# A change to a kernel

A Trainium2 kernel in raw Bass. Each change is traced through the code before it is run; then its result is given, and at the end why.

## The inputs

From the reference program:

~~~python
kernel_name = 'mk_adaln_attn_ffn_d1_seqx_r8_1ab20b'
~~~

The reference program's inputs, by name, type and shape:

~~~text
x: float32 [128, 32, 256]
itok_B_1_198: int32 [128]
itok_B_0_6: int32 [128]
L0_cond_weights: float32 [200, 32, 32]
L0_attn_W_qkv: float32 [768, 256]
L0_attn_W_out: float32 [256, 256]
L0_cond2_W: float32 [256, 256]
L0_cond2_A: float32 [8, 16, 256]
L0_cond2_Bm: float32 [8, 256, 16]
L0_cond2_scalings: float32 [8]
L0_ffn_w_gate: float32 [256, 1024]
L0_ffn_w_up: float32 [256, 1024]
L0_ffn_w_down: float32 [1024, 256]
~~~

## The kernel

This version passes the check below. Parts that the changes do not touch are left out, as marked.

~~~python
from contextlib import ExitStack
import concourse.bass as bass
from concourse import mybir
F32 = mybir.dt.float32
F32R = mybir.dt.float32r
BF16 = mybir.dt.bfloat16
I32 = mybir.dt.int32
U32 = mybir.dt.uint32
ALU = mybir.AluOpType
ACT = mybir.ActivationFunctionType
P = 128
ATTN_EPS = 1e-09
def adaln_attn_ffn(
    nc: bass.Bass,
    x_rows: bass.AP,
    x_cols: bass.AP,
    cond_idx: bass.AP,
    first_idx: bass.AP,
    adapter_idx: bass.AP,
    cond_w: bass.AP,
    w_qkv: bass.AP,
    w_out: bass.AP,
# ... lines 23 to 31 left out
):
    ROWS, T = x_rows.shape
    B = cond_idx.shape[0]
    C = ROWS // B
    NT = 512
    TILES = ROWS // NT
    KH = T // P
    GRP = NT // P
    BPG = P // C
    BPT = NT // C
    MEMB = w_gate.shape[1]
    QB = w_gate.shape[2] // P
    NB = QB * MEMB
    HEAD_SCALE = 16 ** -0.5
    assert KH == 2 and MEMB == 4 and QB == 2 and lora_b.shape[0] == P and B == P
    BANK = {"cond0": 0, "cond1": 1, "k0": 0, "q0": 1, "k1": 0, "q1": 1, "v0": 0, "v1": 1,
            "out0": 0, "out1": 1, "xa": 1, "ada0": 0, "ada1": 1}
    BANK_FIRST = {"cond0": 0, "cond1": 1, "k0": 2, "v0": 3, "q0": 4, "k1": 5, "v1": 6, "q1": 7,
                  "out0": 0, "out1": 1, "xa": 2, "ada0": 0, "ada1": 1}
    BANK_AHEAD = {"cond0": 0, "cond1": 1, "k0": 2, "q0": 4, "k1": 5, "q1": 3, "v0": 6, "v1": 7,
                  "out0": 0, "out1": 1, "xa": 1, "ada0": 0, "ada1": 1}
    BANK_NEXT = {"cond0": 0, "cond1": 1, "k0": 4, "q0": 5, "k1": 3, "q1": 4, "v0": 0, "v1": 1,
                 "out0": 0, "out1": 1, "xa": 1, "ada0": 0, "ada1": 1}
    def table(t):
        return {0: BANK_FIRST, AHEAD: BANK_AHEAD, NEXT: BANK_NEXT}.get(t, BANK)
    PHI = ["k0", "q0", "k1", "q1"]
    def is_first(t):
        return t == 0
    def halves(h):
        return slice(0, KH) if h is None else slice(h, h + 1)
    def through(h):
        return KH if h is None else h + 1
    def count(h):
        return KH if h is None else 1
    AHEAD, NEXT = 1, 2
    CUT = 2
    WIN = 0.375
    def columns(c):
        return slice(0, NT) if c is None else slice(NT // CUT * c, NT // CUT * (c + 1))
    ctx = ExitStack()
    with ctx:
        def sb(name, shape, dt=F32):
            return ctx.enter_context(nc.sbuf_tensor(name, shape, dt))
        def banks(name):
            return ctx.enter_context(nc.psum_tensor(name, [P, 2, NT], F32))
        def sem(name):
            return ctx.enter_context(nc.semaphore(name))
        cidx = sb("cidx", [P, 1], I32)
        aidx = sb("aidx", [P, B], I32)
        scalars = sb("scalars", [P, 3])
        lscale, lid, eps = (scalars[:, n:n + 1] for n in range(3))
        fidx = sb("fidx", [P, GRP + 1], I32)
        frow = sb("frow", [P, GRP], I32)
        sb("shelf", [P, 64])
        early = sb("early", [P, 2 * KH * 4 * T], F32R)
        qkv_hi, qkv_lo = (early[:, KH * 3 * T * n:KH * 3 * T * (n + 1)].rearrange("p (h n) -> p h n", h=KH) for n in range(2))
        wo_hi, wo_lo = (early[:, KH * T * n:KH * T * (n + 1)].rearrange("p (h n) -> p h n", h=KH) for n in (6, 7))
        wa_hi, wa_lo = (sb(f"wa_{s}", [P, KH, T], F32R) for s in ("hi", "lo"))
        la_hi, la_lo = (sb(f"la_{s}", [P, KH, P], F32R) for s in ("hi", "lo"))
        lb_hi, lb_lo = (sb(f"lb_{s}", [P, T], F32R) for s in ("hi", "lo"))
        gate_hi, gate_lo = (sb(f"gate_{s}", [P, KH, MEMB, QB * P], F32R) for s in ("hi", "lo"))
        up_hi, up_lo = (sb(f"up_{s}", [P, KH, MEMB, QB * P], F32R) for s in ("hi", "lo"))
        wd_hi, wd_lo = (sb(f"wd_{s}", [P, QB, MEMB, T], F32R) for s in ("hi", "lo"))
        hid = sb("hid", [P, QB, MEMB, NT])
        mag = sb("mag", [P, QB, MEMB, NT])
        sparse = sb("sparse", [P, 2, MEMB, NT], F32R)
        late = early[:, :].rearrange("p (s j n) -> p s j n", s=2, n=NT)
        def sparse_pair(i, m):
            own = late if (i, m) == (TILES - 1, 0) else sparse
            return own[:, 0], own[:, 1]
        raw_gate = hid[:, 0].rearrange("p j n -> p (j n)").rearrange("p (h j q) -> p h j q", h=KH, j=MEMB)
        raw_up = hid[:, 1].rearrange("p j n -> p (j n)").rearrange("p (h j q) -> p h j q", h=KH, j=MEMB)
        raw_s = mag[:, :].rearrange("p m j n -> p (m j n)")
        at = 0
        raws = []
        for n in (KH * 3 * T, KH * T, KH * T, KH * P, T):
            raws.append(raw_s[:, at:at + n])
            at += n
        raw_qkv, raw_wo, raw_wa, raw_la = (r.rearrange("p (h n) -> p h n", h=KH) for r in raws[:4])
        raw_lb = raws[4]
        y = sb("y", [P, KH, NT])
        raw_wd = [r.rearrange("p (j n) -> p j n", j=MEMB)
                  for r in (raw_s[:, at:at + MEMB * T], y[:].rearrange("p h n -> p (h n)"))]
        xrow = sb("xrow", [P, GRP, T])
        bdiag = sb("bdiag", [P, GRP, P])
        xcol = sb("xcol", [P, KH, NT])
        xc_hi, xc_lo = (sb(f"xc_{s}", [P, KH, NT], F32R) for s in ("hi", "lo"))
        x1_hi, x1_lo = xc_hi, xc_lo
        guess = sb("guess", [P, KH, NT])
# ... lines 121 to 124 left out
        xa = sb("xa", [P, NT])
        xa_hi, xa_lo = (sb(f"xa_{s}", [P, NT], F32R) for s in ("hi", "lo"))
        h2_hi, h2_lo = (sb(f"h2_{s}", [P, KH, NT], F32R) for s in ("hi", "lo"))
        silu = sb("silu", [P, 2, NT])
        def cond_split(t):
            if t in (AHEAD, NEXT):
                own = slice(KH * (t - AHEAD), KH * (t - AHEAD + 1))
                return sparse[:, 0, own], sparse[:, 1, own]
            return xc_hi, xc_lo
        def top(t):
            return tops[:, t % 2]
        def bottom(t):
            return bottoms[:, t % 2]
        def phi(t):
            return phi_ahead if t == AHEAD else phi_own
        def expo(t, s):
            return mag[:, 0, s] if t == AHEAD else mag[:, 1, s - 2] if t == NEXT and s >= 2 else guess[:, s % 2]
        def expo_pair(t, d):
            return mag[:, 0, 2 * d:2 * (d + 1)] if t == AHEAD else mag[:, 1, 0:2] if t == NEXT and d == 1 else guess[:]
        first_cond = silu[:, 0, 0:GRP * C].rearrange("p (g d) -> p g d", g=GRP)
        phi_ahead = sb("phi_ahead", [P, KH, 2, NT])
        beats = phi_ahead[:, 0].bitcast(BF16).rearrange("p a (b n) -> p a b n", n=NT)
        inner = sb("inner", [P, 2, NT], BF16)
        wins = sb("wins", [P, NT], BF16)
        carry = sb("carry", [P, NT])
        idle = sb("idle", [P, NT], BF16)
        lmask = sb("lmask", [P, B])
        gathered = y[:].rearrange("p h n -> p (h n)")[:, 0:C * C]
        xrow_ahead = x1[:].rearrange("p h n -> p (h n)").rearrange("p (g t) -> p g t", g=GRP)
        def rows(t):
            return xrow_ahead if t == AHEAD else xrow[:]
        w_sel = nc.dram_tensor("w_sel", (B, C * C), F32).ap()
        gate_ps, up_ps, down_ps, front_ps = (banks(f"{n}_ps") for n in ("gate", "up", "down", "front"))
        all_ps = [front_ps, gate_ps, up_ps, down_ps]
        def front_bank(t, name):
            n = table(t)[name]
            return all_ps[n // 2][:, n % 2]
        def front_banks(t, *names):
            a, b = table(t)[names[0]], table(t)[names[-1]]
            assert a // 2 == b // 2 and b - a == len(names) - 1
            return all_ps[a // 2][:, a % 2:b % 2 + 1]
        idle_ready = sem("idle_ready")
        idx_in = sem("idx_in")
        first_idx_in = sem("first_idx_in")
        first_rows_made = sem("first_rows_made")
        first_cond_in = sem("first_cond_in")
        first_bdiag_made = sem("first_bdiag_made")
        gather_in = sem("gather_in")
        gather_out, ahead_out = sem("gather_out"), sem("ahead_out")
        bdiag_zero = sem("bdiag_zero")
        tables_in = sem("tables_in")
        qkv_in, wproj_in, gate_in, up_in, wd_in = (sem(f"{n}_in") for n in ("qkv", "wproj", "gate", "up", "wd"))
        w_hi_ready = sem("w_hi_ready")
        w_ready = sem("w_ready")
        tables_ready = sem("tables_ready")
        mask_ready = sem("mask_ready")
        xrow_in, xrow_ahead_in, bdiag_in, xcol_in = (sem(f"{n}_in") for n in ("xrow", "xrow_ahead", "bdiag", "xcol"))
        cond_made, phi_in_made, v_made, out_made, xa_made, ada_made = (
            sem(f"{n}_made") for n in ("cond", "phi_in", "v", "out", "xa_product", "ada"))
        cond_freed, v_freed, x1_made, xa_freed, ada_freed = (
            sem(n) for n in ("cond_freed", "v_freed", "x1_made", "xa_freed", "ada_freed"))
        phi_parts = sem("phi_parts")
        phi_made = sem("phi_made")
        xc_hi_made, at_hi_made, x1_hi_made, xa_hi_made, h2_hi_made = (
            sem(f"{n}_hi_made") for n in ("xc", "at", "x1", "xa", "h2"))
        k_summed, kv_summed, bottom_made, top_made, slip_made, rough_made = (
            sem(n) for n in ("k_summed", "kv_summed", "bottom_made", "top_made", "slip_made", "rough_made"))
        ln_made, guess_made, at_made = sem("ln_made"), sem("guess_made"), sem("at_made")
        at_ready, x1_ready, xa_ready = sem("at_ready"), sem("x1_ready"), sem("xa_ready")
        gu_made = sem("gu_made")
        silu_made = sem("silu_made")
# ... lines 196 to 207 left out
        SPLITS = [
# ... lines 209 to 221 left out
        QKV_SPLIT, OUT_SPLIT, PROJ_SPLIT, GATE_UP_SPLIT, ALL_SPLIT = 2, 3, 6, (8, 10), len(SPLITS)
        def made(t, name):
            if name in PHI:
                return phi_in_made, 4 * t + PHI.index(name) + 1
            if name == "xa":
                return xa_made, t + 1
            return {"cond": cond_made, "v": v_made, "out": out_made, "ada": ada_made}[name[:-1]], KH * t + int(name[-1]) + 1
        def freed(t, name):
            if name in PHI:
                return phi_parts, 4 * t + PHI.index(name) + 1
            if name == "xa":
                return xa_freed, t + 1
            return {"cond": cond_freed, "v": v_freed, "out": x1_made, "ada": ada_freed}[name[:-1]], KH * t + int(name[-1]) + 1
        def rows_in(t):
            return (xrow_ahead_in, 16) if t == AHEAD else (xrow_in, 16 * (t if t > AHEAD else t + 1))
        block = ctx.enter_context(nc.Block())
        @block.sync
        def _(sp):
# ... lines 240 to 243 left out
            def load_xrow(t):
                if t > AHEAD:
                    sp.wait_ge(*made(0 if t == NEXT else t - 1, "cond1"))
                sp.dma_start(rows(t), xrow_v[t]).then_inc(rows_in(t)[0], 16)
            def load_bdiag(t):
                sp.wait_ge(*made(t - 1, "cond1"))
                for j in range(BPG):
                    sp.dma_start(bdiag[C * j:C * (j + 1), :, C * j:C * (j + 1)], wsel_v[t, j]).then_inc(bdiag_in, 16)
            def load_xcol(t):
                if not is_first(t):
                    sp.wait_ge(*freed(t - 1, "out1"))
                sp.dma_start(xcol[:], xcol_v[t]).then_inc(xcol_in, 16)
            def store_x1(t):
                sp.wait_ge(*freed(t, "out1"))
                sp.dma_start(y_v[t], x1[:]).then_inc(x1_stored, 16)
            sp.dma_start(fidx[:], first_idx).then_inc(first_idx_in, 16)
            load_xrow(0)
            sp.dma_start(cidx[:], cond_idx).then_inc(idx_in, 16)
            sp.wait_ge(first_cond_in, 16 * GRP)
            sp.dma_start(raw_wo, w_out.rearrange("(h p) n -> p h n", p=P)).then_inc(wproj_in, 16)
            load_xrow(1)
# ... lines 265 to 296 left out
        def _(pool):
            nc.gpsimd.memset(bdiag[:], 0.0).then_inc(bdiag_zero, 1)
            pool.wait_ge(first_rows_made, 1)
            for grp in range(GRP):
                nc.gpsimd.indirect_dma_start(
                    out=first_cond[:, grp], out_offset=None, in_=cond_w.rearrange("s (c d) -> (s c) d", d=C),
                    in_offset=bass.IndirectOffsetOnAxis(ap=frow[:, grp:grp + 1].bitcast(U32), axis=0),
                ).then_inc(first_cond_in, 16)
            pool.wait_ge(idx_in, 16)
            nc.gpsimd.indirect_dma_start(
                out=gathered, out_offset=None, in_=cond_w,
                in_offset=bass.IndirectOffsetOnAxis(ap=cidx[:, 0:1].bitcast(U32), axis=0)).then_inc(gather_in, 16)
            nc.gpsimd.memset(eps[:], ATTN_EPS).then_inc(tables_ready, 1)
            nc.gpsimd.memset(carry[:], 1.0).then_inc(tables_ready, 1)
            pool.wait_ge(tables_ready, 2)
            nc.gpsimd.memset(carry[:].rearrange("p (b l) -> p b l", l=C)[:, :, 0:1], 0.0).then_inc(tables_ready, 1)
            y_v = y_cols.rearrange("(h p) (n r) -> n p h r", p=P, r=NT)
            def add_to_x1(i):
                pool.wait_ge(x1_stored, 16 * (i + 1))
                pool.wait_ge(y_made, KH * (i + 1))
                nc.gpsimd.dma_start(y_v[i], y[:], accum_op=ALU.add).then_inc(y_stored, 16)
            add_to_x1(0)
            for i in range(1, TILES - 1):
                add_to_x1(i)
        @block.tensor
        def _(pe):
            def split_product(ps, terms, start=True, stop=True):
                for n, (w_hi, w_lo, v_hi, v_lo) in enumerate(terms):
                    nc.tensor.matmul(ps, w_hi, v_lo, start=start and n == 0, stop=False)
                    nc.tensor.matmul(ps, w_lo, v_hi, start=False, stop=False)
                    last = nc.tensor.matmul(ps, w_hi, v_hi, start=False, stop=stop and n == len(terms) - 1)
                return last
            def keep_warm(ps, n, emptied=None):
                pe.wait_ge(idle_ready, 1)
                if emptied is not None:
                    pe.wait_ge(*emptied)
                for _ in range(n):
                    nc.tensor.matmul(ps, idle[:, 0:P], idle[:], start=True, stop=True)
            def cond(t):
                pe.wait_ge(*rows_in(t))
                if is_first(t):
                    pe.wait_ge(first_bdiag_made, BPG)
                else:
                    pe.wait_ge(bdiag_in, 16 * BPG * t)
                for h in range(KH):
                    if not is_first(t):
                        pe.wait_ge(*(freed(t - 1, f"cond{h}") if t <= NEXT else freed(t - 2, f"ada{h}")))
                    for g in range(GRP):
                        last = nc.tensor.matmul(front_bank(t, f"cond{h}")[:, P * g:P * (g + 1)],
                                                rows(t)[:, g, P * h:P * (h + 1)], bdiag[:, g, :], start=True, stop=True)
                    last.then_inc(cond_made, 1)
            BANK_BEFORE = {"k0": "cond0", "q0": "cond1", "k1": "k0", "q1": "q0", "v0": "k1", "v1": "q1"}
            BANK_BEFORE_AHEAD = {"k0": "k0", "q0": "q0", "k1": "k1", "q1": "v0", "v0": "v1", "v1": "q1"}
            BANK_BEFORE_NEXT = {"k0": (AHEAD, "q0"), "q0": (AHEAD, "k1"), "k1": (AHEAD, "q1"), "q1": (NEXT, "k0"),
                                "v0": (0, "ada0"), "v1": (0, "ada1")}
            def project(t, name):
                col = T * "qkv".index(name[0]) + P * int(name[1])
                if is_first(t):
                    if name == "k0":
                        pe.wait_ge(w_ready, QKV_SPLIT)
                elif t == AHEAD:
                    pe.wait_ge(*freed(t - 1, BANK_BEFORE_AHEAD[name]))
                elif t == NEXT:
                    pe.wait_ge(*freed(*BANK_BEFORE_NEXT[name]))
                else:
                    pe.wait_ge(*freed(t, BANK_BEFORE[name]))
                for k in range(KH):
                    if name == "k0":
                        pe.wait_ge(*freed(t, f"cond{k}"))
                    hi, lo = cond_split(t)
                    last = split_product(front_bank(t, name), [
                        (qkv_hi[:, k, col:col + P], qkv_lo[:, k, col:col + P], hi[:, k], lo[:, k])],
                        start=k == 0, stop=k == KH - 1)
                last.then_inc(made(t, name)[0], 1)
            def out_proj(t):
                if is_first(t):
                    pe.wait_ge(w_ready, OUT_SPLIT)
                for k in range(KH):
                    pe.wait_ge(at_ready, KH * t + k + 1)
                    for h in range(KH):
                        if k == 0 and t == 0:
                            pe.wait_ge(*freed(NEXT, f"cond{h}"))
                        elif k == 0 and t == TILES - 1:
                            pe.wait_ge(*freed(t - 1, f"ada{h}"))
                        elif k == 0:
                            pe.wait_ge(*freed(t + 1, f"v{h}"))
                        last = split_product(front_bank(t, f"out{h}"), [
                            (wo_hi[:, k, P * h:P * (h + 1)], wo_lo[:, k, P * h:P * (h + 1)], xc_hi[:, k], xc_lo[:, k])],
                            start=k == 0, stop=k == KH - 1)
                        if k == KH - 1:
                            last.then_inc(out_made, 1)
            def lora_in(t):
                if is_first(t):
                    pe.wait_ge(w_ready, PROJ_SPLIT)
                    pe.wait_ge(*freed(t + 1, "k0"))
                for k in range(KH):
                    pe.wait_ge(x1_ready, KH * t + k + 1)
                    last = split_product(front_bank(t, "xa"), [(la_hi[:, k], la_lo[:, k], x1_hi[:, k], x1_lo[:, k])],
                                         start=k == 0, stop=k == KH - 1)
                last.then_inc(xa_made, 1)
            def adapted(t):
                def from_x1(h):
                    cols = slice(P * h, P * (h + 1))
                    split_product(front_bank(t, f"ada{h}"), [
                        (wa_hi[:, k, cols], wa_lo[:, k, cols], x1_hi[:, k], x1_lo[:, k]) for k in range(KH)], stop=False)
                def from_adapter(h):
                    cols = slice(P * h, P * (h + 1))
                    split_product(front_bank(t, f"ada{h}"), [(lb_hi[:, cols], lb_lo[:, cols], xa_hi[:], xa_lo[:])],
                                  start=False).then_inc(ada_made, 1)
                from_x1(0)
                if is_first(t):
                    from_x1(1)
                pe.wait_ge(xa_ready, t + 1)
                from_adapter(0)
                if not is_first(t):
                    from_x1(1)
                from_adapter(1)
            def gate_up(i, b):
                m, j = divmod(b, MEMB)
                cols = slice(P * m, P * (m + 1))
                if is_first(i) and b == 0:
                    pe.wait_ge(*freed(NEXT, "q1"))
                if is_first(i) and j == 0:
                    pe.wait_ge(w_ready, GATE_UP_SPLIT[m])
                def gate(ks):
                    return split_product(gate_ps[:, b % 2], [
                        (gate_hi[:, k, j, cols], gate_lo[:, k, j, cols], h2_hi[:, k], h2_lo[:, k])
                        for k in ks], start=ks[0] == 0, stop=ks[-1] == KH - 1)
                def up(ks):
                    return split_product(up_ps[:, b % 2], [
                        (up_hi[:, k, j, cols], up_lo[:, k, j, cols], h2_hi[:, k], h2_lo[:, k])
                        for k in ks], start=ks[0] == 0, stop=ks[-1] == KH - 1)
                if b == 0:
                    pe.wait_ge(*freed(i, "ada0"))
                if not (is_first(i) and b < 2):
                    pe.wait_ge(silu_made, NB * i + b - 1)
# ... lines 433 to 438 left out
                if b == 0:
                    up([0])
                    pe.wait_ge(*freed(i, "ada1"))
                    gate([1]).then_inc(gu_made, 1)
                    up([1]).then_inc(gu_made, 1)
                else:
                    up([0, 1]).then_inc(gu_made, 1)
            def down(i, m):
                if is_first(i) and m == 0:
                    pe.wait_ge(w_ready, ALL_SPLIT)
                    pe.wait_ge(*freed(AHEAD, "v1"))
                if m == 0 and not is_first(i) and i < TILES - 1:
                    pe.wait_ge(y_made, KH * i)
                bank = front_ps if i == TILES - 1 else down_ps
                for j in range(MEMB):
                    pe.wait_ge(sparse_ready, NB * i + MEMB * m + j + 1)
                    for h in range(KH):
                        last = member(i, m, h, j, bank, start=(m == 0 and j == 0), stop=(m == QB - 1 and j == MEMB - 1))
                    last.then_inc(down_made, 1)
            def member(i, m, h, j, bank, start, stop, c=None):
                out = slice(P * h, P * (h + 1))
                sparse_hi, sparse_lo = sparse_pair(i, m)
                return split_product(bank[:, h, columns(c)], [
                    (wd_hi[:, m, j, out], wd_lo[:, m, j, out], sparse_hi[:, j, columns(c)], sparse_lo[:, j, columns(c)])],
                    start=start, stop=stop)
            def last_down(i, c):
                if c == 1:
                    pe.wait_ge(y_made, KH * i)
                bank = down_ps if c == 1 else front_ps
                for a in range(2):
                    pe.wait_ge(sparse_ready, NB * i + MEMB * (QB - 1 + c) + 2 * (a + 1))
                    for h in range(KH):
                        for j in (2 * a, 2 * a + 1):
                            last = member(i, QB - 1, h, j, bank, start=c == 1 and j == 0, stop=j == MEMB - 1, c=c)
                        if a == 1:
                            last.then_inc(down_made, 1)
            def step_1():
                cond(3)
# ... lines 477 to 587 left out
            def head():
                keep_warm(front_bank(0, "cond0"), 30)
                cond(0)
                project(0, "k0")
                project(0, "v0")
                project(0, "q0")
                project(0, "k1")
                project(0, "v1")
                cond(1)
                project(0, "q1")
                project(1, "k0")
                project(1, "q0")
                cond(2)
                project(1, "k1")
                project(1, "q1")
# ... lines 603 to 611 left out
                project(2, "v0")
                project(2, "v1")
                gate_up(0, 0)
                gate_up(0, 1)
                gate_up(0, 2)
                gate_up(0, 3)
                gate_up(0, 4)
                out_proj(1)
                gate_up(0, 5)
                gate_up(0, 6)
                lora_in(1)
                gate_up(0, 7)
                adapted(1)
                gate_up(1, 0)
            head()
            step_1()
            step_2()
            step_3()
            for i in range(4, TILES - 2):
                step(i)
            late_step(TILES - 2)
            last_step()
        @block.scalar
        def _(act):
            def exp_ln_set():
                nc.scalar.preload_act_table_set("natural_log_exp_and_others")
            def silu_set():
                nc.scalar.preload_act_table_set("silu_and_others")
            def split_weight(n):
                raw, hi, _, arrived, count = SPLITS[n]
                act.wait_ge(arrived, count)
                nc.scalar.copy(hi, raw).then_inc(w_hi_ready, 1)
            def cond_hi(t):
                for h in range(KH):
                    act.wait_ge(*made(t, f"cond{h}"))
                    if t > NEXT and h == 0:
                        act.wait_ge(*made(t - 2, "ada1"))
                    nc.scalar.copy(cond_split(t)[0][:, h], front_bank(t, f"cond{h}")).then_inc(xc_hi_made, 1)
            def phi_terms(t, s):
                ps = front_bank(t, PHI[s])
                act.wait_ge(*made(t, PHI[s]))
                if s >= 2 and t not in (AHEAD, NEXT):
                    act.wait_ge(phi_made, 4 * t + s - 1)
                if s == 0 and t > NEXT:
                    act.wait_ge(at_made, KH * t)
                    act.wait_ge(top_made, KH * t)
                if s == 0 and t == NEXT:
                    act.wait_ge(at_made, KH)
                if s == 2 and t == NEXT:
                    act.wait_ge(w_ready, PROJ_SPLIT)
                if t == AHEAD:
                    act.wait_ge(w_ready, OUT_SPLIT if s == PHI.index("q1") else QKV_SPLIT)
                nc.scalar.activation(expo(t, s), ps, ACT.Exp)
                nc.scalar.activation(phi(t)[:, s // 2, s % 2], ps, ACT.Relu).then_inc(phi_parts, 1)
            def first_bdiag():
                act.wait_ge(bdiag_zero, 1)
                act.wait_ge(first_cond_in, 16 * GRP)
                for j in range(BPG // 2, BPG):
                    own = slice(C * j, C * (j + 1))
                    nc.scalar.copy(bdiag[own, :, own], first_cond[own]).then_inc(first_bdiag_made, 1)
            def guess_inverse(t, d=None):
                part = halves(d)
                if is_first(t):
                    act.wait_ge(tables_ready, 3)
                act.wait_ge(bottom_made, KH * t + through(d))
                act.wait_ge(phi_made, 4 * (t + 1) if t != AHEAD else 4 * NEXT + 2)
                nc.scalar.activation(guess[:, part], bottom(t)[:, part], ACT.Ln, bias=eps[:]).then_inc(ln_made, count(d))
                act.wait_ge(ln_made, KH * t + through(d))
                nc.scalar.activation(guess[:, part], guess[:, part], ACT.Exp, scale=-1.0).then_inc(guess_made, count(d))
            def attn_hi(t, d):
                act.wait_ge(at_made, KH * t + d + 1)
                if is_first(t):
                    act.wait_ge(*made(t, "q1"))
                elif NEXT <= t < TILES - 1:
                    act.wait_ge(*made(t + 1, "v1"))
                else:
                    act.wait_ge(*made(t - 1, "ada1"))
                nc.scalar.copy(xc_hi[:, d], top(t)[:, d]).then_inc(at_hi_made, 1)
            def x1_hi_part(t, h):
                act.wait_ge(*freed(t, f"out{h}"))
                nc.scalar.copy(x1_hi[:, h], x1[:, h]).then_inc(x1_hi_made, 1)
            def xa_hi_part(t):
                act.wait_ge(*freed(t, "xa"))
                nc.scalar.copy(xa_hi[:], xa[:]).then_inc(xa_hi_made, 1)
            def h2_hi_part(t, h):
                act.wait_ge(*made(t, f"ada{h}"))
                if not is_first(t):
                    act.wait_ge(gu_made, 2 * NB * t)
                nc.scalar.copy(h2_hi[:, h], front_bank(t, f"ada{h}")).then_inc(h2_hi_made, 1)
            def silu_gate(i, b):
                act.wait_ge(gu_made, 2 * (NB * i + b) + 1)
                if not (is_first(i) and b < 2):
                    act.wait_ge(hid_made, NB * i + b - 1)
                nc.scalar.activation(silu[:, b % 2], gate_ps[:, b % 2], ACT.Silu).then_inc(silu_made, 1)
            def magnitude(i, b):
                m, j = divmod(b, MEMB)
                act.wait_ge(hid_made, NB * i + b + 1)
                if is_first(i) and b < MEMB + 2:
                    act.wait_ge(phi_made, 4 * AHEAD + b // 2 * 2 + 2 if b < MEMB else 4 * (NEXT + 1))
                if is_first(i) and b >= MEMB + 2:
                    act.wait_ge(w_ready, ALL_SPLIT - 1)
                nc.scalar.activation(mag[:, m, j], hid[:, m, j], ACT.Abs).then_inc(mag_made, 1)
            def sparse_hi_part(i, m, a, c=None):
                pair = slice(2 * a, 2 * (a + 1))
                act.wait_ge(sparse_made, NB * i + MEMB * (m + (c or 0)) + 2 * (a + 1))
                if is_first(i) and m == 0:
                    act.wait_ge(*made(AHEAD + a, "v1"))
                elif (i, m) == (TILES - 1, 0):
                    act.wait_ge(*made(i, "out1"))
                elif i == TILES - 1:
                    act.wait_ge(down_made, NB * i)
                else:
                    act.wait_ge(down_made, NB * i + MEMB * (m - 1) + 2 * (a + 1))
                sparse_hi = sparse_pair(i, m)[0]
                nc.scalar.copy(sparse_hi[:, pair, columns(c)], hid[:, m, pair, columns(c)]).then_inc(sparse_hi_made, 1)
            def down_out(i):
                act.wait_ge(down_made, NB * (i + 1))
                if not is_first(i):
                    act.wait_ge(y_stored, 16 * i)
                for h in range(KH):
                    nc.scalar.copy(y[:, h], down_ps[:, h]).then_inc(y_made, 1)
            def step_1():
                cond_hi(3)
# ... lines 735 to 1008 left out
                x1_hi_part(1, 0)
                x1_hi_part(1, 1)
                magnitude(0, 4)
                silu_gate(0, 5)
                silu_gate(0, 6)
                split_weight(11)
                xa_hi_part(1)
                magnitude(0, 5)
                magnitude(0, 6)
                h2_hi_part(1, 0)
                sparse_hi_part(0, 0, 0)
                silu_gate(0, 7)
                h2_hi_part(1, 1)
                sparse_hi_part(0, 0, 1)
            head()
            step_1()
            step_2()
            step_3()
            for i in range(4, TILES - 2):
                step(i)
            late_step(TILES - 2)
            last_step()
        @block.vector
        def _(dve):
            def f32(ap):
                return ap.bitcast(F32)
            def split_weight(n):
                raw, hi, lo, _, _ = SPLITS[n]
                dve.wait_ge(w_hi_ready, n + 1)
                nc.vector.tensor_tensor(lo, raw, f32(hi), ALU.subtract).then_inc(w_ready, 1)
            def cond_lo(t, h=None):
                part = halves(h)
                dve.wait_ge(xc_hi_made, KH * t + through(h))
                names = [f"cond{n}" for n in range(KH)][part]
                hi, lo = cond_split(t)
                nc.vector.tensor_tensor(lo[:, part], front_banks(t, *names), f32(hi[:, part]),
                                        ALU.subtract).then_inc(cond_freed, count(h))
            def phi_sum(t, s):
                dve.wait_ge(phi_parts, 4 * t + s + 1)
                own = phi(t)[:, s // 2, s % 2]
                nc.vector.scalar_tensor_tensor(own, expo(t, s), 1.0, own, ALU.min, ALU.add).then_inc(phi_made, 1)
            def phi_sums(t, d):
                dve.wait_ge(phi_parts, 4 * t + 2 * (d + 1))
                own = phi(t)[:, d]
                nc.vector.scalar_tensor_tensor(own, expo_pair(t, d), 1.0, own, ALU.min, ALU.add).then_inc(phi_made, 2)
            def k_scan(t, d):
                if is_first(t):
                    dve.wait_ge(tables_ready, 3)
                dve.wait_ge(phi_made, 4 * t + 2 * d + 1)
                nc.vector.tensor_tensor_scan(bottom(t)[:, d], carry[:], phi(t)[:, d, 0], 0.0,
                                             ALU.mult, ALU.add).then_inc(k_summed, 1)
            def kv_product(t, h=None):
                part = halves(h)
                dve.wait_ge(phi_made, 4 * t + 2 * through(h) - 1)
                names = [f"v{n}" for n in range(KH)][part]
                for name in names:
                    dve.wait_ge(*made(t, name))
                nc.vector.tensor_tensor(top(t)[:, part], phi(t)[:, part, 0], front_banks(t, *names),
                                        ALU.mult).then_inc(v_freed, count(h))
            def kv_scan(t, d):
                dve.wait_ge(*freed(t, f"v{d}"))
                nc.vector.tensor_tensor_scan(top(t)[:, d], carry[:], top(t)[:, d], 0.0,
                                             ALU.mult, ALU.add).then_inc(kv_summed, 1)
            def ratio_terms(t, h=None):
                part = halves(h)
                dve.wait_ge(phi_made, 4 * t + 2 * through(h))
                dve.wait_ge(k_summed, KH * t + through(h))
                nc.vector.tensor_tensor(bottom(t)[:, part], phi(t)[:, part, 1], bottom(t)[:, part],
                                        ALU.mult).then_inc(bottom_made, count(h))
                dve.wait_ge(kv_summed, KH * t + through(h))
                nc.vector.tensor_tensor(top(t)[:, part], phi(t)[:, part, 1], top(t)[:, part],
                                        ALU.mult).then_inc(top_made, count(h))
            def ratio(t, h=None):
                part = halves(h)
                dve.wait_ge(guess_made, KH * t + through(h))
                nc.vector.scalar_tensor_tensor(bottom(t)[:, part], bottom(t)[:, part], ATTN_EPS, guess[:, part],
                                               ALU.add, ALU.mult).then_inc(slip_made, count(h))
                dve.wait_ge(top_made, KH * t + through(h))
                nc.vector.tensor_tensor(top(t)[:, part], top(t)[:, part], guess[:, part],
                                        ALU.mult).then_inc(rough_made, count(h))
                dve.wait_ge(slip_made, KH * t + through(h))
                dve.wait_ge(rough_made, KH * t + through(h))
                nc.vector.scalar_tensor_tensor(top(t)[:, part], bottom(t)[:, part], 2.0, top(t)[:, part],
                                               ALU.subtract, ALU.mult).then_inc(at_made, count(h))
            def attn_lo(t, h=None):
                part = halves(h)
                dve.wait_ge(at_hi_made, KH * t + through(h))
                nc.vector.tensor_tensor(xc_lo[:, part], top(t)[:, part], f32(xc_hi[:, part]),
                                        ALU.subtract).then_inc(at_ready, count(h))
            def residual(t, h=None):
                part = halves(h)
                dve.wait_ge(xcol_in, 16 * (t + 1))
                if not is_first(t):
                    dve.wait_ge(x1_stored, 16 * t)
                names = [f"out{n}" for n in range(KH)][part]
                for name in names:
                    dve.wait_ge(*made(t, name))
                nc.vector.scalar_tensor_tensor(x1[:, part], front_banks(t, *names), -HEAD_SCALE, xcol[:, part],
                                               ALU.mult, ALU.add).then_inc(x1_made, count(h))
            def x1_lo_part(t, h=None):
                part = halves(h)
                dve.wait_ge(x1_hi_made, KH * t + through(h))
                nc.vector.tensor_tensor(x1_lo[:, part], x1[:, part], f32(x1_hi[:, part]),
                                        ALU.subtract).then_inc(x1_ready, count(h))
            def mask_lora(t):
                if is_first(t):
                    dve.wait_ge(mask_ready, 1)
                dve.wait_ge(*made(t, "xa"))
                own = lmask[:, bass.ds(t * BPT, BPT)].unsqueeze(2).to_broadcast([P, BPT, C])
                nc.vector.tensor_tensor(xa[:].rearrange("p (b l) -> p b l", l=C),
                                        front_bank(t, "xa").rearrange("p (b l) -> p b l", l=C),
                                        own, ALU.mult).then_inc(xa_freed, 1)
            def xa_lo_part(t):
                dve.wait_ge(xa_hi_made, t + 1)
                nc.vector.tensor_tensor(xa_lo[:], xa[:], f32(xa_hi[:]), ALU.subtract).then_inc(xa_ready, 1)
            def h2_lo_part(t, h=None):
                part = halves(h)
                dve.wait_ge(h2_hi_made, KH * t + through(h))
                names = [f"ada{n}" for n in range(KH)][part]
                nc.vector.tensor_tensor(h2_lo[:, part], front_banks(t, *names), f32(h2_hi[:, part]),
                                        ALU.subtract).then_inc(ada_freed, count(h))
            def hidden(i, b):
                m, j = divmod(b, MEMB)
                if not is_first(i) and j % 2 == 0:
                    dve.wait_ge(sparse_ready, NB * (i - 1) + MEMB * m + j + 2)
                if is_first(i) and j == 0:
                    dve.wait_ge(w_ready, GATE_UP_SPLIT[1] - 1 + m)
                dve.wait_ge(silu_made, NB * i + b + 1)
                dve.wait_ge(gu_made, 2 * (NB * i + b) + 2)
                nc.vector.tensor_tensor(hid[:, m, j], silu[:, b % 2], up_ps[:, b % 2], ALU.mult).then_inc(hid_made, 1)
            SEL = 8
            def select_base(i, m, c):
                return SEL * (QB * i + m + (c or 0))
            def select_compare(i, m, c=None):
                dve.wait_ge(mag_made, NB * i + MEMB * (m + 1))
                if not c and not (is_first(i) and m == 0):
                    dve.wait_ge(sparse_made, NB * i + MEMB * m)
                cols = columns(c)
                pairs = mag[:, m].rearrange("p (a b) n -> p a b n", b=2)
                nc.vector.tensor_tensor(inner[:, :, cols], pairs[:, :, 0, cols], pairs[:, :, 1, cols],
                                        ALU.is_ge).then_inc(sel_step, 1)
                nc.vector.tensor_tensor(beats[:, 0, :, cols], mag[:, m, 0:2, cols], mag[:, m, 2:4, cols],
                                        ALU.is_ge).then_inc(sel_step, 1)
                nc.vector.tensor_tensor(beats[:, 1, :, cols], mag[:, m, 0:2, cols], mag[:, m, 3:1:-1, cols],
                                        ALU.is_ge).then_inc(sel_step, 1)
            def select_count(i, m, c=None):
                base = select_base(i, m, c)
                cols = columns(c)
                dve.wait_ge(sel_step, base + 3)
                nc.vector.tensor_tensor(beats[:, 0, :, cols], beats[:, 0, :, cols], beats[:, 1, :, cols],
                                        ALU.add).then_inc(sel_step, 1)
                dve.wait_ge(sel_step, base + 4)
                nc.vector.tensor_tensor(wins[:, cols], beats[:, 0, 0, cols], beats[:, 0, 1, cols],
                                        ALU.add).then_inc(sel_step, 1)
                dve.wait_ge(sel_step, base + 5)
                nc.vector.tensor_scalar(wins[:, cols], wins[:, cols], WIN, None, ALU.mult).then_inc(sel_step, 1)
            def select_rank(i, m, c=None):
                cols = columns(c)
                both = wins[:, cols].unsqueeze(1).to_broadcast([P, 2, cols.stop - cols.start])
                dve.wait_ge(sel_step, select_base(i, m, c) + 6)
                nc.vector.tensor_tensor(beats[:, 0, :, cols], both, inner[:, :, cols], ALU.add).then_inc(sel_step, 1)
                nc.vector.tensor_tensor(beats[:, 1, :, cols], both, inner[:, :, cols], ALU.subtract).then_inc(sel_step, 1)
            def select_keep(i, m, c=None):
                cols = columns(c)
                dve.wait_ge(sel_step, select_base(i, m, c) + 8)
                for j, (rank, bound, op) in enumerate([
                        (beats[:, 0, 0, cols], 1.25, ALU.is_ge), (beats[:, 1, 0, cols], 0.25, ALU.is_ge),
                        (beats[:, 1, 1, cols], 0.25, ALU.is_le), (beats[:, 0, 1, cols], 1.25, ALU.is_le)]):
                    nc.vector.scalar_tensor_tensor(hid[:, m, j, cols], rank, bound, hid[:, m, j, cols],
                                                   op, ALU.mult).then_inc(sparse_made, 1)
            def sparse_lo_part(i, m, a, c=None):
                pair, cols = slice(2 * a, 2 * (a + 1)), columns(c)
                dve.wait_ge(sparse_hi_made, 2 * (QB * i + m + (c or 0)) + a + 1)
                sparse_hi, sparse_lo = sparse_pair(i, m)
                nc.vector.tensor_tensor(sparse_lo[:, pair, cols], hid[:, m, pair, cols],
                                        f32(sparse_hi[:, pair, cols]), ALU.subtract).then_inc(sparse_ready, 2)
# ... lines 1185 to 1414 left out
            def idle_operand():
                nc.vector.memset(idle[:], 0.0).then_inc(idle_ready, 1)
            def first_rows():
                dve.wait_ge(first_idx_in, 16)
                nc.vector.scalar_tensor_tensor(frow[:], fidx[:, 0:GRP], float(C), fidx[:, GRP:].to_broadcast([P, GRP]),
                                               ALU.mult, ALU.add).then_inc(first_rows_made, 1)
            def first_bdiag():
                dve.wait_ge(bdiag_zero, 1)
                dve.wait_ge(first_cond_in, 16 * GRP)
                for j in range(BPG // 2):
                    own = slice(C * j, C * (j + 1))
                    nc.vector.tensor_copy(bdiag[own, :, own], first_cond[own]).then_inc(first_bdiag_made, 1)
            def adapter_masks():
                dve.wait_ge(tables_in, 48)
                nc.vector.tensor_scalar(lmask[:], aidx[:], lid[:], lscale[:], ALU.is_equal,
                                        ALU.mult).then_inc(mask_ready, 1)
# ... lines 1431 to 1519 left out
def kernel(**inputs):
# ... lines 1521 to 1525 left out
    B, C, T = x.shape
    rows = x.reshape(B * C, T)
    NA, RANK, _ = g["L0_cond2_A"].shape
    S = g["L0_cond_weights"].shape[0]
    GATE = g["L0_ffn_w_gate"].shape
    def members(w):
        return w.reshape(GATE[0], GATE[1] // 4, 4).transpose(0, 2, 1)
    arrays = {
# ... lines 1534 to 1536 left out
        "first_idx": _np.concatenate(
            [_np.repeat(g["itok_B_1_198"][:512 // C].reshape(-1, 128 // C).T, C, axis=0),
             _np.tile(_np.arange(C, dtype=_np.int32), 128 // C).reshape(128, 1)], axis=1),
# ... lines 1540 to 1554 left out
    args = [nc.dram_tensor(k, v.shape, mybir.dt.from_np(v.dtype), kind="ExternalInput").ap()
            for k, v in arrays.items()]
    args.append(nc.dram_tensor("out_y", (T, B * C), F32, kind="ExternalOutput").ap())
# ... lines 1558 to 1561 left out
~~~

## The check

Each version is built for the chip and then run in the instruction-level simulator with its race detector on. The run must end, and the outputs must be finite and agree with the reference within bounds. A version can fail by a data race, a semaphore race, a deadlock, NaN or inf, wrong values, a read of memory that it has not written, or a refusal by the build. The simulator fills memory that was never written with NaN and refuses most reads of bytes that still belong to an earlier tile.

## Change 1, to the kernel above

~~~diff
--- before.py
+++ after.py
@@ -65,6 +65,7 @@
         return KH if h is None else 1
     AHEAD, NEXT = 1, 2
     CUT = 2
+    ROW_TILES, HALF = 2, P // 2
     WIN = 0.375
     def columns(c):
         return slice(0, NT) if c is None else slice(NT // CUT * c, NT // CUT * (c + 1))
@@ -159,6 +160,12 @@
         def front_bank(t, name):
             n = table(t)[name]
             return all_ps[n // 2][:, n % 2]
+        def cond_ps(t, h):
+            both = front_banks(t, "cond0", "cond1")
+            return (both if h is None else both[:, :, NT // KH * h:NT // KH * (h + 1)]).rearrange(
+                "p a (m d) -> p a m d", d=HALF)
+        def by_rows(v, h):
+            return v[:, halves(h)].rearrange("p h n -> p (h n)").rearrange("p (m a d) -> p a m d", a=ROW_TILES, d=HALF)
         def front_banks(t, *names):
             a, b = table(t)[names[0]], table(t)[names[-1]]
             assert a // 2 == b // 2 and b - a == len(names) - 1
@@ -338,13 +345,18 @@
                     pe.wait_ge(first_bdiag_made, BPG)
                 else:
                     pe.wait_ge(bdiag_in, 16 * BPG * t)
+                if not is_first(t):
+                    for h in range(KH):
+                        pe.wait_ge(*(freed(t - 1, f"cond{h}") if t <= NEXT else freed(t - 2, f"ada{h}")))
                 for h in range(KH):
-                    if not is_first(t):
-                        pe.wait_ge(*(freed(t - 1, f"cond{h}") if t <= NEXT else freed(t - 2, f"ada{h}")))
                     for g in range(GRP):
-                        last = nc.tensor.matmul(front_bank(t, f"cond{h}")[:, P * g:P * (g + 1)],
-                                                rows(t)[:, g, P * h:P * (h + 1)], bdiag[:, g, :], start=True, stop=True)
-                    last.then_inc(cond_made, 1)
+                        for a in range(ROW_TILES):
+                            own = slice(HALF * a, HALF * (a + 1))
+                            at = NT // KH * h + HALF * g
+                            last = nc.tensor.matmul(front_bank(t, f"cond{a}")[:, at:at + HALF],
+                                                    rows(t)[own, g, P * h:P * (h + 1)], bdiag[own, g, own],
+                                                    start=True, stop=True)
+                last.then_inc(cond_made, KH)
             BANK_BEFORE = {"k0": "cond0", "q0": "cond1", "k1": "k0", "q1": "q0", "v0": "k1", "v1": "q1"}
             BANK_BEFORE_AHEAD = {"k0": "k0", "q0": "q0", "k1": "k1", "q1": "v0", "v0": "v1", "v1": "q1"}
             BANK_BEFORE_NEXT = {"k0": (AHEAD, "q0"), "q0": (AHEAD, "k1"), "k1": (AHEAD, "q1"), "q1": (NEXT, "k0"),
@@ -642,11 +654,11 @@
                 act.wait_ge(arrived, count)
                 nc.scalar.copy(hi, raw).then_inc(w_hi_ready, 1)
             def cond_hi(t):
+                act.wait_ge(*made(t, "cond1"))
+                if t > NEXT:
+                    act.wait_ge(*made(t - 2, "ada1"))
                 for h in range(KH):
-                    act.wait_ge(*made(t, f"cond{h}"))
-                    if t > NEXT and h == 0:
-                        act.wait_ge(*made(t - 2, "ada1"))
-                    nc.scalar.copy(cond_split(t)[0][:, h], front_bank(t, f"cond{h}")).then_inc(xc_hi_made, 1)
+                    nc.scalar.copy(by_rows(cond_split(t)[0], h), cond_ps(t, h)).then_inc(xc_hi_made, 1)
             def phi_terms(t, s):
                 ps = front_bank(t, PHI[s])
                 act.wait_ge(*made(t, PHI[s]))
@@ -1039,9 +1051,8 @@
             def cond_lo(t, h=None):
                 part = halves(h)
                 dve.wait_ge(xc_hi_made, KH * t + through(h))
-                names = [f"cond{n}" for n in range(KH)][part]
                 hi, lo = cond_split(t)
-                nc.vector.tensor_tensor(lo[:, part], front_banks(t, *names), f32(hi[:, part]),
+                nc.vector.tensor_tensor(by_rows(lo, h), cond_ps(t, h), f32(by_rows(hi, h)),
                                         ALU.subtract).then_inc(cond_freed, count(h))
             def phi_sum(t, s):
                 dve.wait_ge(phi_parts, 4 * t + s + 1)
~~~

### Trace

1. The hunks, in order.
- Constants: `ROW_TILES, HALF = 2, P // 2` give 2 and 64.
- Helpers: `cond_ps(t, h)` views the two cond banks as p a m d. `by_rows(v, h)` views a split buffer the same way.
- PE `cond`: both bank waits move ahead of all matmuls. Each 128-row matmul becomes two 64-row ones, row half `a` going to bank `cond{a}`. `cond_made` rises by KH=2 once, on the last matmul.
- ACT `cond_hi`: one wait on `cond1`, then copies through the new views; `xc_hi_made` still rises by 1 per half.
- DVE `cond_lo`: the same views; `cond_freed` still rises by `count(h)`.

2. Names. `cond_ps` calls `front_banks`, whose `def` stands later, but the call happens only when the engine blocks are traced, so it is bound by then. Its assertion needs cond0 and cond1 adjacent in one tensor. All four tables give 0 and 1, both in `front_ps`. `at` and `own` in `cond` are local. Closed.

3. Is the arithmetic unchanged? `bdiag` is filled by `bdiag[C * j:C * (j + 1), :, C * j:C * (j + 1)]` and zeroed elsewhere. `gathered` takes C*C columns out of KH*NT=1024, so C is at most 32. `BPG = P // C` blocks of C tile 128, and with such C dividing 128 no block crosses row 64. The off-diagonal 64x64 quarters are therefore zero, and `bdiag[own, g, own]` holds all that contributes. Half 0 produces columns 128g..128g+63 of group g, and half 1 the next 64. Nothing is lost by not summing them.

4. Do the places agree? The write goes to bank a, column `NT // KH * h + HALF * g`, that is 256h+64g.
- First trip, h=0, g=0, a=0: bank 0, columns 0:64.
- Middle, h=0, g=3, a=1: bank 1, columns 192:256.
- Last, h=1, g=3, a=1: bank 1, columns 448:512.

Together they cover both 512-column banks once. `cond_ps(t, 1)` takes columns 256:512 of both banks, with m=g over 4 groups of 64. `by_rows(v, 1)` splits `v[:, 1]` as n=128m+64a+d, so bank a, group m, d lands at 128g+64a+d of half 1. With h=None, m runs over 8 as 4h+g on both sides. Values match.

5. Are the operands legal? `by_rows` has free steps 64, 128, 1 and counts 2, 4 or 8, 64; `cond_ps` has 512, 64, 1. That is three free dimensions, and the Trainium skill's page on DVE scalar operands gives `s3s3d3_tt` three 3-D patterns, the partition count being carried apart. `sparse[:, 0, own]` for t=1, 2 is two contiguous 512 rows, so `(h n)` merges. `bitcast(F32)` on F32R keeps the element size. The DVE op has one PSUM input and two SBUF operands, all starting at partition 0. A copy that reads two banks is not a new kind of access either: the earlier h=None form of `cond_lo` spanned both. Closed.

6. Is the row tile legal, and can the two halves collide? Both SBUF operands start at partition 0 or 64 with K=64, matching row groups; the output starts at partition 0 with 128 rows. The Trainium skill's PSUM page forbids different row tiles from accessing one bank at the same time. Here the bank is chosen by `a` alone, so row tile 0 writes only cond0's bank and row tile 1 only cond1's. Each matmul has `start=True, stop=True`, so clearing the bits of a bank harms no open sum. Earlier `keep_warm` matmuls use all 128 rows and precede in the queue. Closed by `front_bank(t, f"cond{a}")`.

7. Does one increment of 2 on the last matmul cover all sixteen? The Trainium skill's TensorE page states that matmuls start and end in program order, concurrent tiles included. `made(t, "cond1")` is 2t+2: values go 2, 4, 6. `load_xrow` and `load_bdiag` wait for that value, so their buffers are overwritten only after the last read. Any wait for cond0 at 2t+1 is met by the same increment, merely later.

8. Does moving the bank waits create a cycle? h=0 now also waits for `freed(t - 1, "cond1")` or `freed(t - 2, "ada1")`. The old loop waited for these before h=1, and old `cond_hi(t)` needed cond1 before it could end. ACT therefore already had to finish its part of ada1 before completing this function. On DVE only a `cond_lo(t, 0)` placed ahead of the `h2_lo_part` that frees ada1 could close a cycle; its call sites are left out. The moved waits are needed, since h=0 now writes both banks. `cond_hi` retains `made(t - 2, "ada1")` before overwriting `xc_hi`.

9. What does `freed(t, "cond0")` mean now? `cond_lo(t, 0)` frees columns 0:256 of both banks, not the whole of bank 0. For t=0, 1, 2, k0 goes to banks 2, 2, 4, so its early start touches neither cond bank. `cond(1)` and `cond(2)` wait for both values.

10. For t>=3, k0 is in bank 0, cond0's bank. `project` waits for `freed(t, "cond0")`, issues three matmuls into bank 0, and only then waits for cond1. With halved calls, value 2t+1 would admit these writes while `cond_hi` or `cond_lo` still reads bank 0 columns 256:512: a bank conflict. With `cond_lo(t)`, `count(None)` is 2, the value jumps from 2t to 2t+2 after both columns sets are read, and no gap exists. `out_proj(0)` raises the same question with `freed(NEXT, "cond0")` before bank 0, additionally behind `at_ready` from DVE. The call sites in DVE's step functions and head are left out, so which form is used for t>=2 cannot be settled.

11. `project` reads `hi[:, k], lo[:, k]` after `freed(t, f"cond{k}")`. `by_rows(lo, k)` writes exactly half k before that increment, so the SBUF dependence holds in either form.

12. Weighing: values, shapes, row-tile banks and semaphore totals all close. The riskiest access is k0's write to bank 0 for t>=3; it closes if `cond_lo` is called whole there, through `then_inc(cond_freed, count(h))`. A halved call would make it a data race. No printed line shows a halved call, so the forecast is a pass, with the race as the main alternative.

Verdict before the run: it passes the check (chance of passing: 69 in 100).

### Result

The version failed with a data race.

~~~text
PsumBankConflict: PSUM bank conflict (core 0): DVE READ(front_ps) and the earlier Activation READ(front_ps) both use PSUM bank 6, partitions 0-31, and nothing orders them: the earlier instruction is Activation instruction #10 and engine DVE is only synchronized with Activation instructions through #9.
Prior Instruction I-2490 : ACT TensorCopy out=[dt.float32r@xc_hi_set+512:[[1024, 128], [64, 2], [128, 4], [1, 64]]] in=[dt.float32@front_ps_set+256:[[1024, 128], [512, 2], [1, 256]]]  update:S[xc_hi_made]++1
Current Instruction I-3351 : DVE TensorTensor wait:S[xc_hi_made]>=1 out=[dt.float32r@xc_lo_set:[[1024, 128], [64, 2], [128, 4], [1, 64]]] in=[dt.float32@front_ps_set:[[1024, 128], [512, 2], [1, 256]], dt.float32@xc_hi_set:[[1024, 128], [64, 2], [128, 4], [1, 64]]] op=AluOpType.subtract  update:S[cond_freed]++1
~~~

## Trying a fix

The message names I-2490, Activation instruction #10, which reads `front_ps` at +256, and I-3351 on DVE, which reads from +0 after `xc_hi_made` >= 1. Both have step 512, count 2, so each spans both cond banks. I-2490 is the h=1 copy of `cond_hi(0)`; I-3351 is `cond_lo(0, 0)`, whose `KH * t + through(h)` is 1 and covers only the first copy, #9. The new `cond_ps` set this off: a half used to be one bank, now it is half the columns of both. The repair below puts every DVE read in `cond_lo` after both copies. The same slip is at `project` for k0, t>=3, and at `out_proj(0)`: `freed` of cond0 no longer empties bank 0, so both must wait for cond1.

~~~diff
--- before.py
+++ after.py
@@ -358,5 +358,5 @@
                                                     start=True, stop=True)
                 last.then_inc(cond_made, KH)
-            BANK_BEFORE = {"k0": "cond0", "q0": "cond1", "k1": "k0", "q1": "q0", "v0": "k1", "v1": "q1"}
+            BANK_BEFORE = {"k0": "cond1", "q0": "cond1", "k1": "k0", "q1": "q0", "v0": "k1", "v1": "q1"}
             BANK_BEFORE_AHEAD = {"k0": "k0", "q0": "q0", "k1": "k1", "q1": "v0", "v0": "v1", "v1": "q1"}
             BANK_BEFORE_NEXT = {"k0": (AHEAD, "q0"), "q0": (AHEAD, "k1"), "k1": (AHEAD, "q1"), "q1": (NEXT, "k0"),
@@ -388,5 +388,5 @@
                     for h in range(KH):
                         if k == 0 and t == 0:
-                            pe.wait_ge(*freed(NEXT, f"cond{h}"))
+                            pe.wait_ge(*freed(NEXT, "cond1"))
                         elif k == 0 and t == TILES - 1:
                             pe.wait_ge(*freed(t - 1, f"ada{h}"))
@@ -1051,5 +1051,5 @@
             def cond_lo(t, h=None):
                 part = halves(h)
-                dve.wait_ge(xc_hi_made, KH * t + through(h))
+                dve.wait_ge(xc_hi_made, KH * (t + 1))
                 hi, lo = cond_split(t)
                 nc.vector.tensor_tensor(by_rows(lo, h), cond_ps(t, h), f32(by_rows(hi, h)),
~~~

Both ACT copies of a step follow one another with no wait between them, so waiting for the second adds no cycle. On PE the moved waits pass over three matmuls of k0 or `out_proj(0)` that increment nothing, so they add none either. All totals stay. The remaining risk is a left-out DVE order in which `cond_lo` depends on work behind it, or a later bank conflict that the first message hid; a pass is the likelier outcome. Chance of passing: 86 in 100.

The patched version passed the check.

The run confirms that no race is left in the simulator; the patched version was not run on a chip. Moving `cond_lo`'s wait cures the fault, giving up the overlap of its first half with ACT's second copy; the row tiles stay. "The same slip is at `project` for k0, t>=3, and at `out_proj(0)`" guesses at left-out call sites: it holds only if `cond_lo` is halved there. Those two hunks were not tested alone.

## Why change 1 failed

The rule comes from the message and from the Trainium skill's PSUM page: two engines on one bank and quadrant collide at disjoint columns too, ScalarE-read with VectorE-read included. By that page such reads, where they overlap in time on a chip, raise error 1004 and mostly return wrong data. Before the change DVE read cond0's bank while ACT's second copy read cond1's, so the per-half wait was enough.

The trace in hindsight. Step 6 asked about bank collisions for the matmuls only, and no step set `cond_hi`'s second copy against `cond_lo`'s first half. Step 4 had the needed fact, that `cond_ps(t, 1)` takes "columns 256:512 of both banks". Step 5 closed the two-bank copy by pointing to `cond_lo`'s earlier `h=None` form, which is DVE's; no printed ACT instruction read two banks before the change. Step 9 cleared t=0 by checking PE's writes only: where k0 goes, and what `cond(1)` and `cond(2)` wait for.

Step 10 came close: it named `cond_hi` and `cond_lo` as readers of a half-read bank 0, but took the partner to be a PE write (k0's, or `out_proj(0)`'s) and limited the question to t>=2. The reader pair needs no PE write and can arise at any t whose `cond_lo` call is halved.

Step 12 leaned on whole calls, although `h=None`, `count(h)` and k0's separate waits on `cond{k}` pointed to halved ones.

Step 10's own conflict is a separate one. Ordering DVE after both copies does not remove it for a halved call, since value 2t+1 would still come before DVE has read columns 256:512 of bank 0. In the patched version the waits for cond1 close it; whether any left-out call needs them is not shown.

To carry over. When a change turns a split by PSUM bank into a split by columns across banks, check each pair of engines that the per-half semaphore lets overlap, reads against reads included, because disjoint columns of one bank and quadrant still collide.
